# A change to a kernel

A Trainium2 kernel in raw Bass. Each change is traced through the code before it is run; then its result is given, and at the end why.

## The inputs

From the reference program:

~~~python
kernel_name = 'mk_decoder_postln_d2_seqx_r4_a55b09'
~~~

The reference program's inputs, by name, type and shape:

~~~text
x: float32 [4, 1024, 256]
ctx_1024: float32 [4, 77, 256]
L0_attn_rel_pos: float32 [1]
L0_attn_Wq: float32 [256, 256]
L0_attn_Wk: float32 [256, 256]
L0_attn_Wv: float32 [256, 256]
L0_attn_Wo: float32 [256, 256]
L0_xattn_W_out: float32 [256, 256]
L0_xattn_b_out: float32 [256]
L0_ffn_router_w: float32 [256, 64]
L0_ffn_router_b: float32 [64]
L0_ffn_w1: float32 [64, 256, 64]
L0_ffn_b1: float32 [64, 64]
L0_ffn_w2: float32 [64, 64, 256]
L0_ffn_b2: float32 [64, 256]
L0_ffn_sw1: float32 [2, 256, 512]
L0_ffn_sb1: float32 [2, 512]
L0_ffn_sw2: float32 [2, 512, 256]
L0_ffn_sb2: float32 [2, 256]
L1_attn_w_q: float32 [64, 256]
L1_attn_w_k: float32 [64, 256]
L1_attn_w_v: float32 [64, 256]
L1_attn_w_o: float32 [256, 64]
L1_attn_gate: float32 [1]
L1_attn_memory: float32 [64, 64]
L1_attn_memory_norm: float32 [64]
L1_xattn_W_q: float32 [256, 256]
L1_xattn_W_k: float32 [256, 256]
L1_xattn_W_v: float32 [256, 256]
L1_xattn_W_o: float32 [256, 256]
L1_xattn_b_o: float32 [256]
L1_ffn_router_w: float32 [8, 256]
L1_ffn_w_gate: float32 [8, 512, 256]
L1_ffn_w_up: float32 [8, 512, 256]
L1_ffn_w_down: float32 [8, 256, 512]
~~~

## The kernel

This version passes the check below. Parts that the changes do not touch are left out, as marked.

~~~python
from contextlib import ExitStack
import numpy as np
import concourse.bass as bass
from concourse import mybir
F32 = mybir.dt.float32
ALU = mybir.AluOpType
ACT = mybir.ActivationFunctionType
AX = mybir.AxisListType
P = 128
NB, SEQ, DM = 4, 1024, 256
NT = NB * SEQ
KC = DM // P
CTX = 77
XH, XD = 16, 16
VW = XD + 1
# ... lines 16 to 22 stand in the diff
E1, H1, K1 = 8, 512, 2
# ... lines 24 to 38 left out
        for job, ring in jobs:
# ... lines 40 to 43 left out
def take(nc, sems, name):
    sems.append(nc.alloc_semaphore(name))
    return sems[-1]
class Shared:
    def __init__(self, nc, sems):
        self.full = {k: take(nc, sems, f"full{k}") for k in ("w", 0, 1, 2, 3)}
        self.free = {k: take(nc, sems, f"free{k}") for k in ("w", 0, 1, 2, 3)}
        self.uses = {}
        self.dve_step, self.pool_step = Count(take(nc, sems, "dve_step")), Count(take(nc, sems, "pool_step"))
        self.turned, self.ready = take(nc, sems, "turned"), take(nc, sems, "ready")
# ... lines 54 to 56 left out
class SharedExperts:
    def __init__(self, nc, ctx, sems):
        def sb(name, shape):
            return ctx.enter_context(nc.sbuf_tensor(f"shared_{name}", shape, F32))
        self.wide = ctx.enter_context(nc.psum_tensor("wide", [P, 4, 512], F32))
        self.sw2, self.sw1 = sb("sw2", [P, UNITS, DM]), sb("sw1", [P, KC, ES * HS])
        self.sx, self.sh, self.sb1 = sb("sx", [P, 2, KC, NB * P]), sb("sh", [P, 2, NB * P]), sb("sb1", [P, UNITS])
        self.sw1_in, self.sw2_in, self.sb1_in = (take(nc, sems, f"shared_{n}_in") for n in ("sw1", "sw2", "sb1"))
        self.sx_in = [take(nc, sems, f"shared_sx_in{k}") for k in range(2)]
# ... lines 66 to 81 stand in the diff
            ins = nc.tensor.matmul(sp_h, self.sw1[:, c, u * P:(u + 1) * P], self.sx[:, s % 2, c], start=c == 0,
# ... lines 83 to 90 left out
    def outward(self, nc, pe, n, sp_y):
# ... lines 92 to 95 left out
        for b in range(NB):
            ins = nc.tensor.matmul(sp_y[b // 2][:, b % 2 * DM:(b % 2 + 1) * DM], self.sh[:, n % 2, b * P:(b + 1) * P],
                                   self.sw2[:, u], start=u == 0 and b % 2 == 0, stop=u == UNITS - 1,
# ... lines 99 to 104 stand in the diff
    def __call__(self, ins):
# ... lines 106 to 113 left out
        step = Step(pool, self.link)
# ... lines 115 to 131 left out
    for job in order:
# ... lines 133 to 144 left out
    for job in order:
        out.append(job)
        if job in behind:
# ... lines 148 to 152 left out
SEQUENCE0 = [
    ("wo", 1, 0), ("wo", 1, 1), ("put", 3, 0), ("v", 0, 0), ("v", 0, 1), ("ln1", 1, 0),
    ("wout", 2, 0), ("wout", 2, 1), ("cwt", 3, 0), ("put", 3, 1), ("qk", 0, 0), ("x1t", 1, 0), ("x1t", 1, 1),
# ... lines 156 to 170 stand in the diff
                    spare=None, route=None, block=None,
                    over=(), kept=(), late_on_pool=None, late_on_vector=None, units=None):
    first = layer == 0
    order = with_units(steady(SEQUENCE0)) if first else with_late(steady(SEQUENCE1))
    prep_jobs = [] if first else [(("key", b, 0), "narrow") for b in range(NB)]
    plan = Banks(prep_jobs + bank_jobs(order), {"wide": ["w"], "narrow": [0, 1, 2, 3]}, shared.uses)
# ... lines 177 to 183 stand in the diff
        def sem(name):
            return take(nc, sems, f"{name}_{layer}")
# ... lines 186 to 192 left out
        sel = sb("sel", [P, 4, CTX])
        causal = sb("causal", [P, P])
        keys = sb("keys", [P, NB, KC, 2 * CTX])
        vals = sb("vals", [CTX, NB, XH, 2 * XD])
# ... lines 197 to 214 left out
            peak_t = sb("peak_t", [P, TS])
        pt = sb("pt", [P, 2, XH * P])
        ctx_t = pt[:, 0, 0:NB * KC * CTX].rearrange("p (b c k) -> p b c k", b=NB, c=KC)
        att_t = sb("att_t", [P, KC, TS])
        rden = sb("rden", [P, XH])
        x2t = sb("x2t", [P, KC, TS])
# ... lines 221 to 225 left out
        before = sb("before", [P, P])
# ... lines 227 to 229 left out
        pages = sb("pages", [P, 2, E])
# ... lines 231 to 238 stand in the diff
        slot = sb("slot", [P, NB, K])
        if first:
            xt = units.sw2[:].rearrange("p (k c n) m -> p k c (n m)", k=2, c=KC)
            wqk = sb("wqk", [P, KC, 2 * DM])
            wv = sb("wv", [P, KC, DM])
            wo = sb("wo", [P, KC, DM])
            scale_qk = sb("scale_qk", [P, 4, P])
            decay_s = sb("decay_s", [P, 2])
# ... lines 247 to 250 left out
            sb2 = sb("sb2", [P, 2, DM])
            qk = units.sw1[:].rearrange("p c (a n) -> p (c a) n", a=2)
            v, kr = (units.sx[:, k].rearrange("p c (b n) -> p (c b) n", b=2) for k in range(2))
            prob = spare[:, 0:4096].rearrange("p (h n) -> p h n", h=2)
# ... lines 255 to 266 stand in the diff
        else:
            xt, qt = (units.sw2[:].rearrange("p (k c n) m -> p k c (n m)", k=2, c=KC)[:, k] for k in range(2))
            wlin = sb("wlin", [P, KC, 3, MEM])
            wo = sb("wo", [P, DM])
# ... lines 271 to 278 left out
            iota = sb("iota", [P, E])
# ... lines 280 to 289 stand in the diff
            combt = sb("combt", [P, 2 * P])
            x2 = units.sw1[:].rearrange("p k (b n) -> p k b n", b=NB)
# ... lines 292 to 300 left out
        x_in = [sem(f"x_in{k}") for k in range(2)]
        xt_in = [sem(f"xt_in{k}") for k in range(2)] if first else None
# ... lines 303 to 305 left out
        att_done = sem("att_done")
        x1b_done = sem("x1b_done")
        x2_done = sem("x2_done")
        state_done = sem("state_done") if first else None
        lg_done = sem("lg_done")
        ex_done = sem("ex_done")
        sent_rows = [sem(f"sent_rows{k}") for k in range(1 if first else 2)]
# ... lines 313 to 317 left out
            sent_cols = sem("sent_cols")
            sent_place, sent_cw = sem("sent_place"), sem("sent_cw")
# ... lines 320 to 324 left out
        def filled(eng, job):
            k, use = plan.place[job]
            eng.wait_ge(full[k], use + 1)
            return psum[k]
        def emptied(eng, job):
            k, use = plan.place[job]
            eng.wait_ge(free[k], use + 1)
        def empties(ins, job):
            ins.then_inc(free[plan.place[job][0]], 1)
# ... lines 334 to 369 left out
        def begin_here(eng):
            for of_before, count in over:
                eng.wait_ge(of_before, count)
# ... lines 373 to 389 stand in the diff
                sp.dma_start(dst_ap, src_ap).then_inc(consts_soon, 16)
# ... lines 391 to 394 left out
            load_t(1)
# ... lines 396 to 402 stand in the diff
                                 zero[:].unsqueeze(1).broadcast_to([P, CLEAR * R0 // P, DM])).then_inc(blank[k], 16)
                if n == 1:
                    sp.dma_start(units.sb1[:], d["sb1"]).then_inc(units.sb1_in, 16)
# ... lines 406 to 412 stand in the diff
                    sp.wait_ge(x1b_done, n)
                    load(n + 1)
# ... lines 415 to 424 stand in the diff
                    load_t(n + 2)
                if n == STEPS - 1:
                    filled(sp, ("v", n, 1))
                    filled(sp, ("qk", n, 3))
                    sp.dma_start(units.sw2[:], d["sw2"].rearrange("e (c p) n -> p (e c) n", p=P)).then_inc(units.sw2_in, 16)
                    filled(sp, ("up", n, 0))
# ... lines 431 to 437 stand in the diff
# ... lines 438 to 440 left out
                    sp.dma_start(route[n - 2, 0], place[:].rearrange("p b e -> p (b e)")).then_inc(sent_place, 16)
            for n in range(0 if first else STEPS + 3):
# ... lines 443 to 447 left out
                if 2 <= n < STEPS:
                    filled(sp, ("x1t", n - 2, 0))
                    filled(sp, ("x1t", n - 2, 1))
                    sp.wait_ge(x1b_done, n - 1)
# ... lines 452 to 462 stand in the diff
        def _(pool):
            step = Step(pool, shared.pool_step)
# ... lines 465 to 526 left out
        def _(act):
# ... lines 528 to 535 left out
            for job in order:
# ... lines 537 to 546 left out
                if stage in ("x0t", "x1t", "x2t"):
# ... lines 548 to 554 stand in the diff
# ... lines 555 to 558 left out
                    empties(nc.scalar.activation(grow[:, 1], ps[:], ACT.Relu), job)
                if stage == "lv":
# ... lines 561 to 567 stand in the diff
                if stage == "q":
                    move(qt[:, p], filled(act, job)[:], job)
                if stage == "mt":
# ... lines 571 to 577 stand in the diff
# ... lines 578 to 586 left out
                if stage == "ln2":
                    act.wait_ge(rstd[1], i + 1)
                    if not first and i >= 2:
                        act.wait_ge(scattered[i % 2], 16 * NB * K1 * (i // 2))
                        act.wait_ge(sent_rows[i % 2], 16 * (i // 2))
# ... lines 592 to 596 left out
        def _(dve):
# ... lines 598 to 619 left out
            if not first:
                for n in range(LATE, LATE + 3):
# ... lines 622 to 628 stand in the diff
# ... lines 629 to 637 left out
            def lay_out():
# ... lines 639 to 645 left out
                if not first:
# ... lines 647 to 650 left out
                    make(nc.vector.tensor_reduce(small[:, 3:4], mem_norm[:], AX.X, ALU.add))
# ... lines 652 to 658 stand in the diff
# ... lines 659 to 674 left out
            for job in order:
# ... lines 676 to 680 left out
                if stage == "res":
                    dve.wait_ge(x1_done, NB * (i + 1))
                    nc.vector.tensor_tensor(x1b[:, i % ahead], x[:, i % 2], bout[:].unsqueeze(1).broadcast_to([P, NB, DM]),
                                            ALU.add).then_inc(x1b_done, 1)
# ... lines 685 to 689 left out
                if stage == "ret":
                    ps = filled(dve, job)
                    empties(nc.vector.tensor_tensor(
                        prob[:, p].rearrange("p (m n) -> p m n", n=P), ps[:].rearrange("p r (m n) -> p (r m) n", n=P),
                        causal[:].unsqueeze(1).broadcast_to([P, 16, P]), ALU.mult), job)
# ... lines 695 to 710 stand in the diff
# ... lines 711 to 718 left out
                if stage == "num":
# ... lines 720 to 731 left out
                    nc.vector.tensor_tensor(comb[:, p:NB:2], part[:, p, 0], part[:, p, 1], ALU.add)\
# ... lines 733 to 743 stand in the diff
# ... lines 744 to 760 left out
                if stage == "pv":
                    ps = filled(dve, job)
# ... lines 763 to 779 stand in the diff
# ... lines 780 to 876 left out
        def _(pe):
# ... lines 878 to 885 left out
            def quarter(r):
                return slice(32 * r, 32 * (r + 1))
            def toks(b):
                return slice(b * P, (b + 1) * P)
# ... lines 890 to 892 left out
            else:
                pe.wait_ge(consts, CONSTS)
                for b in range(NB):
# ... lines 896 to 900 left out
# ... lines 901 to 909 stand in the diff
                if first and job == ("wo", 0, 0):
# ... lines 911 to 921 left out
                if stage in ("tri", "num") or (stage == "wo" and not first):
                    if p:
                        continue
                    outs = [take_bank((stage, i, h)) for h in range(2)]
# ... lines 926 to 937 stand in the diff
# ... lines 938 to 957 left out
                if stage == "mix":
                    emptied(pe, ("v", i, p))
                    emptied(pe, ("ret", i, p))
                    pe.wait_ge(state_done, i + 1)
# ... lines 962 to 1022 left out
                if stage == "tri":
                    pe.wait_ge(sig_done, i + 1)
                    for b in range(2):
                        for h in range(2):
                            lanes = slice(h * MEM, (h + 1) * MEM)
                            ins = mm(outs[h][:, b * P:(b + 1) * P], sig[lanes, 1, b], sig[lanes, 0, b], start=True,
                                     stop=True)
# ... lines 1030 to 1045 stand in the diff
                                     start=False, stop=True, skip_group_check=True)
# ... lines 1047 to 1056 stand in the diff
                    for b in range(2):
# ... lines 1058 to 1060 left out
                if stage == "wo" and not first:
                    emptied(pe, ("ct", i, 0))
                    for b in range(2):
                        for h in range(2):
                            lanes = slice(h * MEM, (h + 1) * MEM)
# ... lines 1066 to 1075 left out
                if stage == "mx":
# ... lines 1077 to 1080 left out
                        emptied(pe, ("q", i, 1))
# ... lines 1082 to 1088 stand in the diff
                    for b in range(NB):
                        ins = tr(out[:, toks(b)], peak[:, b], ident[:])
# ... lines 1091 to 1117 stand in the diff
# ... lines 1118 to 1140 left out
                if stage == "b2":
                    emptied(pe, ("cwt", i, 0))
                    for bb in range(2):
                        ins = mm(out[:, bb * DM:(bb + 1) * DM], cwt[:, toks(2 * p + bb)], b2[:], start=True, stop=True)
# ... lines 1145 to 1151 stand in the diff
        return ([(sent_rows[k], 16 * len(range(k, STEPS, 2))) for k in range(2)] + [(slot_done, STEPS)],
# ... lines 1153 to 1204 left out
def feed_phase(nc, sems, shared_sems, d, w1, w_in, lists, page_ends, results, slots, weights, last_x2, last_slots, src, src_t, dst,
# ... lines 1206 to 1208 left out
    QUADS, NX, NW1, NW2, NY, NG, NA = QUADS0, 3, 2, 3, 2, 4, 2
    order = feed_order()
    with ExitStack() as ctx:
        def sb(name, shape, dt=F32):
            return ctx.enter_context(nc.sbuf_tensor(f"e_{name}", shape, dt))
        def sem(name):
            return take(nc, sems, f"e_{name}")
        def bank(name):
            return ctx.enter_context(nc.psum_tensor(f"e_{name}", [P, 512], F32))
# ... lines 1218 to 1221 left out
        acc = [spare[:, n:n + NB * DM].rearrange("p (b n) -> p b n", b=NB) for n in (5120, 7168)]
        base = spare[:, 4096:5120].rearrange("p (b n) -> p b n", b=NB)
# ... lines 1224 to 1236 left out
        xt = sb("xt", [P, 2, 2, 2, KC, P])
# ... lines 1238 to 1247 left out
        turned = shared_sems.turned
        x_in = [sem(f"x_in{n}") for n in range(NX)]
# ... lines 1250 to 1254 left out
        base_in, base_sent = sem("base_in"), sem("base_sent")
        acc_in = [sem(f"acc_in{k}") for k in range(NA)]
# ... lines 1257 to 1263 left out
        stored = [sem(f"stored{k}") for k in range(NA)]
        ready = shared_sems.ready
        loads2 = [(ident[:], d["ident"]), (tile_no[:], d["tile_no"].rearrange("p b k -> p (b k)"))]
        for h in range(2):
# ... lines 1268 to 1275 stand in the diff
        def rows_of(dram, j):
            return dram[4 * j * R0:4 * (j + 1) * R0, :].rearrange("(h a p) n -> p h a n", h=2, a=2)
        def scale(pool, s):
            pool.wait_ge(mv_done, s + 1)
            nc.gpsimd.tensor_tensor(mv[:, s % 2, :, 2], mv[:, s % 2, :, 1], eps[:], ALU.add).then_inc(ve_done, 1)
            pool.wait_ge(ve_done, s + 1)
# ... lines 1282 to 1293 stand in the diff
                for n in range(NY):
# ... lines 1295 to 1301 left out
            if c:
                shared_sems.rest(pool)
# ... lines 1304 to 1310 left out
        def add_up(dve, n):
            s, k = n // K0, n % K0
            if k == 0:
                dve.wait_ge(acc_in[s % NA], 16 * (s // NA + 1))
# ... lines 1315 to 1358 left out
        def _(sp):
            def load_quad(j):
                if j >= NX:
                    sp.wait_ge(x_full, j - NX + 1)
                sp.dma_start(x[:, j % NX], rows_of(lists, j)).then_inc(x_in[j % NX], 16)
            def store_quad(j):
                sp.wait_ge(y_done, j + 1)
                sp.dma_start(rows_of(results, j), y[:, j % NY]).then_inc(sent[j % NY], 16)
# ... lines 1367 to 1376 stand in the diff
            begin_here(sp)
# ... lines 1378 to 1383 left out
            shared = 2
# ... lines 1385 to 1604 left out
        over = [(sent[n], 16 * len(range(n, QUADS, NY))) for n in range(NY)] + [(base_sent, 16 * STEPS)]
# ... lines 1606 to 1608 left out
    at = {}
# ... lines 1610 to 1630 left out
def gated_phase(nc, sems, shared, d, wg, wu, w_in, lists, page_ends, results, slots, weights, src, dst, block, over,
# ... lines 1632 to 1634 left out
    NX, NY, NG, NA, NW = 3, 3, 4, 3, 3
    UNITS1 = STEPS * NB
    order = gated_order()
    with ExitStack() as ctx:
        def sb(name, shape, dt=F32):
            return ctx.enter_context(nc.sbuf_tensor(f"d_{name}", shape, dt))
        def sem(name):
            return take(nc, sems, f"d_{name}")
        def bank(name):
            return ctx.enter_context(nc.psum_tensor(f"d_{name}", [P, 512], F32))
        gp, up = [wide[:, k] for k in range(2)], [wide[:, 2 + k] for k in range(2)]
# ... lines 1646 to 1654 left out
        xt = sb("xt", [P, 2, KC, P])
# ... lines 1656 to 1660 left out
        acc = sb("acc", [P, NA, NB, DM])
# ... lines 1662 to 1668 left out
        x_in = [sem(f"x_in{k}") for k in range(NX)]
# ... lines 1670 to 1675 left out
        acc_in = [sem(f"acc_in{k}") for k in range(NA)]
        got = [sem(f"got{k}") for k in range(NG)]
        summed, mv_done, ve_done, rstd = sem("summed"), sem("mv_done"), sem("ve_done"), sem("rstd")
# ... lines 1679 to 1685 stand in the diff
        def page(dram, T):
            return dram[T * R1:(T + 1) * R1, :]
        @block.sync
        def _(sp):
            def load(T):
                if T >= NX:
                    sp.wait_ge(x_full, T - NX + 1)
                sp.dma_start(x[:, T % NX], page(lists, T)).then_inc(x_in[T % NX], 16)
# ... lines 1694 to 1700 stand in the diff
# ... lines 1701 to 1710 left out
            for kind, n in order:
# ... lines 1712 to 1718 left out
                if kind == "out":
                    s, b = n // NB, n % NB
# ... lines 1721 to 1727 stand in the diff
# ... lines 1728 to 1730 left out
        def _(pool):
            begin_here(pool)
            nc.gpsimd.memset(half[:], -0.5)
            nc.gpsimd.memset(eps[:], LN_EPS).then_inc(shared.ready, 1)
            pool.wait_ge(shared.ready, 2)
# ... lines 1736 to 1746 left out
            def scale(u):
                pool.wait_ge(mv_done, u + 1)
                nc.gpsimd.tensor_tensor(mv[:, u % 4, 2:3], mv[:, u % 4, 1:2], eps[:], ALU.add).then_inc(ve_done, 1)
# ... lines 1750 to 1887 left out
def decoder(nc, a, out):
    def scratch(name, shape):
        return nc.dram_tensor(name, shape, F32, kind="Internal").ap()
    res1, res1_t = scratch("res1", [NT, DM]), scratch("res1_t", [DM, NT])
    lists0, results0 = scratch("lists0", [ROWS0, DM]), scratch("results0", [ROWS0, DM])
    mid = scratch("mid", [NT, DM])
    route0 = scratch("route0", [STEPS, 2, P, NB * E0])
    res2 = scratch("res2", [NT, DM])
    layer0 = {k: a[k] for k in ("ident", "head_mask", "causal", "ctx_t", "ctx", "decay_q", "decay_s", "block_mask", "before",
                                "ones_sq")}
    layer0.update(wq=a["L0_wq"], wk=a["L0_wk"], wv=a["L0_wv"], wo=a["L0_wo"], wout=a["L0_wout"], bout=a["L0_bout"],
                  router=a["L0_router"], router_b=a["L0_router_b"], b2=a["L0_b2"], sb2=a["L0_sb2"],
                  sw1=a["L0_sw1"], sw2=a["L0_sw2"], sb1=a["L0_sb1"])
    layer1 = {k: a[k] for k in ("ident", "head_mask", "ctx_t", "causal", "iota", "before", "ones_sq")}
    layer1.update(wq1=a["L1_mq"], wk1=a["L1_mk"], wv1=a["L1_mv"], wo1=a["L1_mo"], gate=a["L1_gate"],
                  memory=a["L1_memory"], mem_norm=a["L1_norm"], mem_norm_rows=a["L1_norm_rows"],
                  wq=a["L1_wq"], wk=a["L1_wk"], wv=a["L1_wv"], wout=a["L1_wout"], bout=a["L1_bout"],
                  router=a["L1_router"])
    with ExitStack() as ctx:
        big = ctx.enter_context(nc.sbuf_tensor("big", [P, 4 * 4096], F32))
        sems = []
        w_in = ctx.enter_context(nc.semaphore("w_in"))
        page_ends0 = ctx.enter_context(nc.sbuf_tensor("page_ends0", [P, STEPS, E0], F32))
        slots0 = ctx.enter_context(nc.sbuf_tensor("slots0", [P, NB, STEPS, K0], mybir.dt.uint32))
        weights0 = ctx.enter_context(nc.sbuf_tensor("weights0", [P, NB, STEPS, K0], F32))
# ... lines 1913 to 1917 left out
        def load_layer0(sp, n):
            sp.dma_start(as_cols[0], a["L0_w1"].rearrange("(c p) n -> p c n", p=P)).then_inc(w_in, 16)
        def load_layer1(sp, n):
# ... lines 1921 to 1923 left out
        shared = Shared(nc, sems)
        shared.rest = Rest(nc, ctx, shared.pool_step)
# ... lines 1926 to 1932 stand in the diff
                nc, sems, shared, dict(w2=a["L0_w2"], b1=a["L0_b1"], ident=a["ident"], tile_no=a["dest"]), as_cols[0], w_in, lists0, page_ends0, results0,
# ... lines 1934 to 1940 stand in the diff
                        lists0, page_ends1, results0, slots1, weights1, res2, out,
                        block, over, put_before, experts.wide)
def shape_constants():
    gamma = 1.0 - 2.0 ** (-5.0 - np.arange(RH))
    at = np.arange(P)
# ... lines 1946 to 2001 left out
~~~

## The check

Each version is built for the chip and then run in the instruction-level simulator with its race detector on. The run must end, and the outputs must be finite and agree with the reference within bounds. A version can fail by a data race, a semaphore race, a deadlock, NaN or inf, wrong values, a read of memory that it has not written, or a refusal by the build. The simulator fills memory that was never written with NaN and refuses most reads of bytes that still belong to an earlier tile. The race detector takes semaphore waits and drains, with what follows from them, as order. Queue order serves between TensorE's matmuls and transposes, except in the row-tile case below; on another engine it does not order a compute instruction's write after an earlier compute instruction's read, whatever the distance. It also counts as data races, when nothing orders them, two engines on one PSUM bank and 32-partition quadrant, reads included; two matmuls from different row tiles of one tiling mode into one bank and quadrant; and two Pool instructions in which different Q7 cores both read or both write the same 16 partitions, the cores being counted from each operand's start partition. A wait on an engine's compute instruction covers its earlier compute instructions. Most reads of SBUF or PSUM bytes last written under another tensor's name are refused, padding included.

## Change 1, to the kernel above

~~~diff
--- before.py
+++ after.py
@@ -16,7 +16,9 @@
 QH = 4 * CTX
 RH, RD = 8, 32
 MEM = 64
-STEPS = SEQ // P
+TS = NB * P
+STEPS = NT // TS
+TILES = SEQ // TS
 LN_EPS = 1e-5
 CLIP = 1e-6
 E0, H0, HS, ES = 64, 64, 512, 2
@@ -66,16 +68,14 @@
         self.full, self.done = take(nc, sems, "shared_full"), take(nc, sems, "shared_done")
         self.out_full = take(nc, sems, "shared_out_full")
     def load_rows(self, sp, src_t, s):
-        for b in range(NB):
-            at = b * SEQ + s * P
-            sp.dma_start(self.sx[:, s % 2, :, b * P:(b + 1) * P],
-                         src_t[:, at:at + P].rearrange("(c p) n -> p c n", p=P)).then_inc(self.sx_in[s % 2], 16)
+        sp.dma_start(self.sx[:, s % 2], src_t[:, s * TS:(s + 1) * TS].rearrange("(c p) n -> p c n", p=P))\
+            .then_inc(self.sx_in[s % 2], 16)
     def inward(self, nc, pe, n, sp_h):
         s, u = n // UNITS, n % UNITS
         if n == 0:
             pe.wait_ge(self.sw1_in, 16 * ES)
         if u == 0:
-            pe.wait_ge(self.sx_in[s % 2], 64 * (s // 2 + 1))
+            pe.wait_ge(self.sx_in[s % 2], 16 * (s // 2 + 1))
         if n:
             pe.wait_ge(self.done, n)
         for c in range(KC):
@@ -99,6 +99,8 @@
                                    skip_group_check=True)
         if u == UNITS - 1:
             ins.then_inc(self.out_full, 1)
+def rows_of_step(dram, i):
+    return dram[i * TS:(i + 1) * TS, :].rearrange("(j p) n -> p j n", p=P)
 class Step:
     def __init__(self, eng, link):
         self.eng, self.link = eng, link
@@ -156,15 +158,15 @@
     ("mx", 1, 0), ("ln2", 2, 0), ("qk", 0, 1), ("b2", 3, 0), ("b2", 3, 1), ("mx", 1, 1), ("res", 1, 0), ("put", 3, 2),
     ("qk", 0, 2), ("x2t", 2, 0), ("x2t", 2, 1), ("mx", 1, 2), ("put", 3, 3), ("qk", 0, 3), ("mx", 1, 3), ("put", 3, 4),
     ("kt", 0, 0), ("ret", 0, 0), ("kt", 0, 1), ("put", 3, 5), ("mt", 1, 0), ("rt", 2, 0), ("put", 3, 6), ("put", 3, 7),
-    ("sc", 1, 0), ("mix", 0, 0), ("top", 2, 0), ("ret", 0, 1), ("pv", 1, 0), ("sc", 1, 1), ("mix", 0, 1), ("up", 0, 0),
+    ("up", 0, 0), ("sc", 1, 0), ("mix", 0, 0), ("top", 2, 0), ("ret", 0, 1), ("pv", 1, 0), ("sc", 1, 1), ("mix", 0, 1),
     ("rank", 2, 0), ("sc", 1, 2), ("pv", 1, 1), ("sc", 1, 3), ("pv", 1, 2), ("pv", 1, 3),
 ]
 SEQUENCE1 = [
-    ("kvt", 1, 0), ("mt", 3, 0), ("wo", 2, 0), ("wo", 2, 1), ("sc", 3, 0), ("ln2", 4, 0), ("num", 1, 0), ("num", 1, 1),
+    ("kvt", 1, 0), ("mt", 3, 0), ("wo", 2, 0), ("wo", 2, 1), ("up", 1, 0), ("sc", 3, 0), ("ln2", 4, 0), ("num", 1, 0), ("num", 1, 1),
     ("rank", 5, 0), ("sc", 3, 1), ("x2t", 4, 0), ("ln1", 2, 0), ("x2t", 4, 1), ("pv", 3, 0), ("sc", 3, 2), ("pv", 3, 1),
     ("put", 5, 0), ("x1t", 2, 0), ("x1t", 2, 1), ("rt", 4, 0), ("top", 4, 0), ("sc", 3, 3), ("pv", 3, 2), ("q", 2, 0),
     ("pv", 3, 3), ("q", 2, 1), ("x0t", 0, 0), ("x0t", 0, 1), ("mx", 2, 0), ("wout", 3, 0), ("mx", 2, 1), ("lqk", 0, 0),
-    ("up", 1, 0), ("sig", 0, 0), ("mx", 2, 2), ("lv", 0, 0), ("ct", 1, 0), ("tri", 0, 0), ("tri", 0, 1), ("mx", 2, 3),
+    ("sig", 0, 0), ("mx", 2, 2), ("lv", 0, 0), ("ct", 1, 0), ("tri", 0, 0), ("tri", 0, 1), ("mx", 2, 3),
     ("wout", 3, 1),
 ]
 def attention_phase(nc, sems, shared, layer, d, src, src_t, dst, dst_t, experts, prefetch, lists, slots, weights, page_ends,
@@ -177,7 +179,6 @@
     score_scale = 1.0 if first else float(XD) ** -0.5
     E = experts
     R, K = (R0, K0) if first else (R1, K1)
-    TS = NB * P
     with ExitStack() as ctx:
         def sb(name, shape, dt=F32):
             return ctx.enter_context(nc.sbuf_tensor(f"{name}_{layer}", shape, dt))
@@ -231,8 +232,8 @@
         base = sb("base", [P, E])
         book = sb("book", [P, 4, E])
         late = sb("late", [P, NB, E])
-        turned = None if first else sb("turned", [P, 2 * KC * P])
-        ratio = None if first else sb("ratio", [P, KC * P])
+        turned = None if first else sb("turned", [P, TS])
+        ratio = None if first else sb("ratio", [P, TS])
         chosen = sb("chosen", [P, NB, E])
         counts = sb("counts", [P, NB + 1, E])
         place = sb("place", [P, NB, E])
@@ -255,12 +256,12 @@
             z2 = [spare[:, n:n + 1024].rearrange("p (b n) -> p b n", b=NB) for n in (7168, 6144)] + z2
             zero = sb("zero", [P, DM])
             ctx_rows = spare[0:CTX, 4096:4096 + NB * DM].rearrange("k (b n) -> k b n", b=NB)
-            total = sb("total", [P, NB, 2, RD])
+            total = sb("total", [P, TILES * NB + 1, 2, RD])
             state = sb("state", [P, NB, 2, 4, RD])
             ot = sb("ot", [P, KC, TS])
             x2s = sb("x2s", [P, NB, DM])
             rest = sb("rest", [P, NB, E])
-            turned, ratio = sb2[:].rearrange("p a n -> p (a n)"), rest[:].rearrange("p b e -> p (b e)")
+            turned, ratio = sb2[:].rearrange("p a n -> p (a n)"), sb("ratio", [P, TS])
             cw = sb("cw", [P, NB, E])
             cwt = sb("cwt", [E, TS])
             qt = x1t
@@ -280,10 +281,10 @@
             grow = sb("grow", [P, 2, 512])
             sig = sb("sig", [P, 2, 2, P])
             vt = sb("vt", [P, 2 * P])
-            sigk = sb("sigk", [P, NB, MEM])
+            sigk = sb("sigk", [P, NB, 2, MEM])
             v = sb("v", [P, NB, MEM + 1])
             tri = sb("tri", [P, 2, 2, P])
-            state = sb("state", [P, 2, 2 * (MEM + 1)])
+            state = sb("state", [P, TILES * NB, 2 * (MEM + 1)])
             den = sb("den", [P, 2, 3, 4])
             part = sb("part", [P, 2, 2, 2, MEM])
             comb = sb("comb", [P, NB, MEM])
@@ -373,17 +374,15 @@
         @block.sync
         def _(sp):
             def load(i):
-                span = slice(i * P, (i + 1) * P)
                 if kept:
                     of_rows, count = kept[i]
                     sp.wait_ge(of_rows, count)
-                sp.dma_start(x[:, i % 2], src[:, span, :].rearrange("b s n -> s b n")).then_inc(x_in[i % 2], 16)
+                sp.dma_start(x[:, i % 2], rows_of_step(src, i)).then_inc(x_in[i % 2], 16)
             def load_t(i):
-                span = slice(i * P, (i + 1) * P)
                 if first:
-                    for b in range(NB):
-                        sp.dma_start(xt[:, i % 2, :, b * P:(b + 1) * P],
-                                     src_t[b, :, span].rearrange("(c p) n -> p c n", p=P)).then_inc(xt_in[i % 2], 16)
+                    cols = slice(i % TILES * TS, (i % TILES + 1) * TS)
+                    sp.dma_start(xt[:, i % 2], src_t[i // TILES, :, cols].rearrange("(c p) n -> p c n", p=P))\
+                        .then_inc(xt_in[i % 2], 16)
             begin_here(sp)
             load_t(0)
             for dst_ap, src_ap in soon:
@@ -396,7 +395,6 @@
             prefetch(sp, 0)
             if first:
                 sp.wait_ge(pool_ready, 3)
-            out_rows = dst.rearrange("(b s) n -> s b n", b=NB)
             for n in range(STEPS + 3 if first else 0):
                 for k, at in clearing(n):
                     sp.dma_start(lists[at * CLEAR * R0:(at + 1) * CLEAR * R0, :].rearrange("(p t) n -> p t n", p=P),
@@ -406,7 +404,7 @@
                 if 0 <= n - 3 < STEPS:
                     emptied(sp, ("b2", n - 3, 0))
                     emptied(sp, ("b2", n - 3, 1))
-                    sp.dma_start(out_rows[(n - 3) * P:(n - 2) * P], x2s[:]).then_inc(sent_rows[0], 16)
+                    sp.dma_start(rows_of_step(dst, n - 3), x2s[:]).then_inc(sent_rows[0], 16)
                 if 0 < n and n + 1 < STEPS:
                     filled(sp, ("x1t", n - 1, 0))
                     filled(sp, ("x1t", n - 1, 1))
@@ -415,10 +413,8 @@
                 if 0 <= n - 2 < STEPS:
                     emptied(sp, ("x2t", n - 2, 0))
                     emptied(sp, ("x2t", n - 2, 1))
-                    for b in range(NB):
-                        at = b * SEQ + (n - 2) * P
-                        sp.dma_start(dst_t[:, at:at + P].rearrange("(c p) n -> p c n", p=P),
-                                     x2t[:, :, b * P:(b + 1) * P]).then_inc(sent_cols, 16)
+                    sp.dma_start(dst_t[:, (n - 2) * TS:(n - 1) * TS].rearrange("(c p) n -> p c n", p=P), x2t[:])\
+                        .then_inc(sent_cols, 16)
                 if n + 2 < STEPS:
                     filled(sp, ("v", n, 1))
                     filled(sp, ("qk", n, 3))
@@ -431,7 +427,7 @@
                     for e in range(ES):
                         sp.dma_start(units.sw1[:, :, e * HS:(e + 1) * HS],
                                      d["sw1"][e].rearrange("(c p) n -> p c n", p=P)).then_inc(units.sw1_in, 16)
-                    sp.wait_ge(sent_cols, 64 * 2)
+                    sp.wait_ge(sent_cols, 16 * 2)
                     for k in range(2):
                         units.load_rows(sp, dst_t, k)
                 if 0 <= n - 2 < STEPS:
@@ -452,11 +448,11 @@
                     load(n)
                 if 0 <= i < STEPS:
                     sp.wait_ge(x2_done, NB * (i + 1))
-                    sp.dma_start(out_rows[i * P:(i + 1) * P], x2[:, i % 2]).then_inc(sent_rows[i % 2], 16)
+                    sp.dma_start(rows_of_step(dst, i), x2[:, i % 2]).then_inc(sent_rows[i % 2], 16)
             for k, done in enumerate(sent_rows):
                 sp.wait_ge(done, 16 * len(range(k, STEPS, len(sent_rows))))
             if first:
-                sp.wait_ge(sent_cols, 64 * STEPS)
+                sp.wait_ge(sent_cols, 16 * STEPS)
                 sp.wait_ge(sent_place, 16 * STEPS)
                 sp.wait_ge(sent_cw, 16 * STEPS)
         @block.gpsimd
@@ -548,7 +544,7 @@
                     out = {"x0t": xt, "x1t": x1t, "x2t": x2t}[stage]
                     ps = filled(act, job)
                     if stage == "x2t" and first and i:
-                        act.wait_ge(sent_cols, 64 * i)
+                        act.wait_ge(sent_cols, 16 * i)
                     move(out[:, :, p * 2 * P:(p + 1) * 2 * P].rearrange("p c (b n) -> p b c n", b=2),
                          ps[:].rearrange("p (b c n) -> p b c n", b=2, c=KC), job)
                 if stage == "lqk":
@@ -561,7 +557,8 @@
                     move(vt[:], filled(act, job)[:, 0:2 * P], job)
                 if stage == "kvt":
                     ps = filled(act, job)
-                    nc.scalar.activation(sigk[:], ps[:, 0:NB * MEM].rearrange("p (b n) -> p b n", b=NB), ACT.Copy)
+                    nc.scalar.activation(sigk[:], ps[:, 0:NB * MEM].rearrange("p (b n) -> p b n", b=NB).unsqueeze(2)
+                                         .broadcast_to([P, NB, 2, MEM]), ACT.Copy)
                     move(v[:, :, 0:MEM], ps[:, NB * MEM:].rearrange("p (b n) -> p b n", b=NB), job)
                 if stage == "ct":
                     move(combt[:], filled(act, job)[:, 0:2 * P], job)
@@ -571,7 +568,7 @@
                     move(peak_t[:], filled(act, job)[:], job)
                 if stage == "sc":
                     ps = filled(act, job)
-                    empties(nc.scalar.activation(pt[0:CTX, p % 2].rearrange("k (j n) -> k j n", j=4), ps[0:CTX],
+                    empties(nc.scalar.activation(pt[0:CTX, p % 2].rearrange("k (r n) -> k r n", r=4), ps[0:CTX],
                                                  ACT.Exp, scale=score_scale), job)
                 if stage == "rt":
                     act.wait_ge(lg_done, i + 1)
@@ -622,7 +619,6 @@
                     late_on_vector(dve, n)
             begin_here(dve)
             if first:
-                nc.vector.memset(state[:], 0.0).then_inc(state_done, 1)
                 make(nc.vector.memset(total[:], 0.0))
             else:
                 make(nc.vector.memset(state[:], 0.0))
@@ -652,7 +648,7 @@
                     make(nc.vector.tensor_scalar(small[:, 3:4], small[:, 3:4], CLIP, None, ALU.is_ge))
                     make(nc.vector.tensor_tensor(mixw[:, 1:2], small[:, 3:4], small[:, 2:3], ALU.mult))
                     make(nc.vector.tensor_copy(state[:, :, MEM + 1:], memory[:].unsqueeze(1)
-                                               .broadcast_to([P, 2, MEM + 1])))
+                                               .broadcast_to([P, TILES * NB, MEM + 1])))
                 for b in range(NB):
                     if first:
                         kin, vin = ctx_t[:, b], ctx_rows[:, b]
@@ -695,16 +691,19 @@
                 if stage == "up" and first:
                     ps = filled(dve, job)
                     added = ps[:, 0:NB * 2 * RD].rearrange("p (b g n) -> p b g n", b=NB, g=2)
-                    dve.wait_ge(state_done, i + 1)
-                    for g in range(2):
-                        ins = nc.vector.scalar_tensor_tensor(out=total[:, :, g], in0=total[:, :, g],
-                                                             scalar=decay_s[:, g:g + 1], in1=added[:, :, g],
-                                                             op0=ALU.mult, op1=ALU.add)
+                    at = i % TILES * NB
+                    for b in range(NB):
+                        for g in range(2):
+                            ins = nc.vector.scalar_tensor_tensor(out=total[:, at + b + 1, g], in0=total[:, at + b, g],
+                                                                 scalar=decay_s[:, g:g + 1], in1=added[:, b, g],
+                                                                 op0=ALU.mult, op1=ALU.add)
+                        if b < NB - 1:
+                            step(ins)
                     empties(ins, job)
                     emptied(dve, job)
                     for g in range(2):
                         ins = nc.vector.tensor_tensor(
-                            state[:, :, g], total[:, :, g].unsqueeze(2).broadcast_to([P, NB, 4, RD]),
+                            state[:, :, g], total[:, at:at + NB, g].unsqueeze(2).broadcast_to([P, NB, 4, RD]),
                             state_mask[:, g].unsqueeze(1).broadcast_to([P, NB, 4, RD]), ALU.mult)
                     ins.then_inc(state_done, 1)
                 if stage == "sig":
@@ -733,11 +732,14 @@
                         .then_inc(comb_done, 1)
                 if stage == "up" and not first:
                     ps = filled(dve, job)
-                    if i:
-                        emptied(dve, ("up", i - 1, 0))
-                    empties(nc.vector.tensor_tensor(state[:, :, 0:MEM + 1], state[:, :, 0:MEM + 1],
-                                                    ps[:, 0:2 * (MEM + 1)].rearrange("p (b n) -> p b n", b=2),
-                                                    ALU.add), job)
+                    at, n = i % TILES * NB, min(NB, TILES * NB - 1 - i % TILES * NB)
+                    for b in range(n):
+                        ins = nc.vector.tensor_tensor(state[:, at + b + 1, 0:MEM + 1], state[:, at + b, 0:MEM + 1],
+                                                      ps[:, b * (MEM + 1):(b + 1) * (MEM + 1)], ALU.add)
+                        if b < n - 1:
+                            step(ins)
+                    empties(ins, job)
+                    emptied(dve, job)
                 if stage == "wo":
                     dve.wait_ge(x_in[i % 2], 16 * (i // 2 + 1))
                     norm_sums(0, job, x[:, i % 2], x[:, i % 2])
@@ -763,17 +765,14 @@
                     empties(nc.vector.transpose(turned[:], ps[:]), job)
                     emptied(dve, job)
                     step(nc.vector.reciprocal(rden[:], turned[:].rearrange("p (g e) -> p g e", e=2 * XD)[:, :, XD]))
-                    if i or p:
-                        dve.wait_ge(att_done, NB * i + p)
-                    for h in range(2):
-                        ins = nc.vector.tensor_tensor(
-                            ratio[:].rearrange("p (c t h e) -> p h c t e", c=KC, t=4, h=2)[:, h],
-                            turned[:].rearrange("p (c h t e) -> p h c t e", c=KC, h=2, t=4)[:, h, :, :, 0:XD],
-                            rden[:].rearrange("p (c h t) -> p h c t", c=KC, h=2)[:, h].unsqueeze(3)
-                            .broadcast_to([P, KC, 4, XD]), ALU.mult)
-                    step(ins)
-                    nc.vector.transpose(att_t[:, :, p * P:(p + 1) * P], ratio[:].rearrange("p (c n) -> p c n", c=KC))\
-                        .then_inc(att_done, 1)
+                    c, h = p // 2, p % 2
+                    if h == 0 and i + c:
+                        dve.wait_ge(att_done, KC * i + c)
+                    step(nc.vector.tensor_tensor(ratio[:].rearrange("p (t h e) -> p t h e", h=2, e=XD)[:, :, h],
+                                                 turned[:].rearrange("p (t e) -> p t e", e=2 * XD)[:, :, 0:XD],
+                                                 rden[:].unsqueeze(2).broadcast_to([P, XH, XD]), ALU.mult))
+                    if h:
+                        nc.vector.transpose(att_t[:, c], ratio[:]).then_inc(att_done, 1)
                 if stage == "rt":
                     ps = filled(dve, job)
                     logits = ps[:, 0:NB * E].rearrange("p (b e) -> p b e", b=NB)
@@ -901,9 +900,7 @@
                     for c in range(KC):
                         ins = mm(out[0:CTX, DM:2 * DM], ctx_t[:, b, c], wv[:, c], start=c == 0, stop=c == KC - 1)
                     fills(ins, ("key", b, 0))
-            if first:
-                pe.wait_ge(state_done, 1)
-            else:
+            if not first:
                 pe.wait_ge(ready, READY)
             for job in order:
                 stage, i, p = job
@@ -926,12 +923,12 @@
                 else:
                     out = take_bank(job)
                 if stage == "qk":
-                    pe.wait_ge(xt_in[i % 2], 64 * (i // 2 + 1))
+                    pe.wait_ge(xt_in[i % 2], 16 * (i // 2 + 1))
                     for c in range(KC):
                         ins = mm(out[:], wqk[:, c, p * P:(p + 1) * P], xt[:, i % 2, c], start=c == 0, stop=c == KC - 1)
                     fills(ins, job)
                 if stage == "v":
-                    pe.wait_ge(xt_in[i % 2], 64 * (i // 2 + 1))
+                    pe.wait_ge(xt_in[i % 2], 16 * (i // 2 + 1))
                     for bb in range(2):
                         for c in range(KC):
                             ins = mm(out[:, bb * DM:(bb + 1) * DM], xt[:, i % 2, c, toks(2 * p + bb)], wv[:, c],
@@ -1030,16 +1027,15 @@
                             if b:
                                 fills(ins, (stage, i, h))
                 if stage == "num":
-                    if i:
-                        emptied(pe, ("up", i - 1, 0))
-                    emptied(pe, ("kvt", i, 0))
                     for h in range(2):
                         emptied(pe, ("tri", i, h))
-                    wide_n = 2 * (MEM + 1)
+                    emptied(pe, ("up", i, 0))
+                    wide_n, at = 2 * (MEM + 1), i % TILES * NB
                     for b in range(2):
                         for h in range(2):
                             lanes = slice(h * MEM, (h + 1) * MEM)
-                            mm(outs[h][:, b * wide_n:(b + 1) * wide_n], sig[lanes, 0, b], state[lanes, b], start=True,
+                            mm(outs[h][:, b * wide_n:(b + 1) * wide_n], sig[lanes, 0, b],
+                               state[lanes, at + 2 * b + h], start=True,
                                stop=False, skip_group_check=True)
                         for h in range(2):
                             ins = mm(outs[h][:, b * wide_n:b * wide_n + MEM + 1], tri[:, h, b], v[:, 2 * b + h],
@@ -1047,10 +1043,10 @@
                             if b:
                                 fills(ins, (stage, i, h))
                 if stage == "up" and not first:
-                    for b in range(2):
-                        for h in range(2):
-                            ins = mm(out[h * MEM:(h + 1) * MEM, b * (MEM + 1):(b + 1) * (MEM + 1)],
-                                     sigk[:, 2 * b + h], v[:, 2 * b + h], start=True, stop=True)
+                    emptied(pe, ("kvt", i, 0))
+                    for b in range(NB):
+                        ins = mm(out[:, b * (MEM + 1):(b + 1) * (MEM + 1)], sigk[:, b].rearrange("p h n -> p (h n)"),
+                                 v[:, b], start=True, stop=True)
                     fills(ins, job)
                 if stage == "ct":
                     pe.wait_ge(comb_done, 2 * (i + 1))
@@ -1082,7 +1078,7 @@
                     for c in range(KC):
                         for r in range(4):
                             ins = mm(out[:, r, c * 2 * CTX:(c + 1) * 2 * CTX], qt[quarter(r), c, toks(p)],
-                                     keys[quarter(r), p, c], start=True, stop=True)
+                                     keys[quarter(r), i // TILES, c], start=True, stop=True)
                     fills(ins, job)
                 if stage == "mt":
                     emptied(pe, ("mx", i, NB - 1))
@@ -1091,27 +1087,22 @@
                     fills(ins, job)
                 if stage == "sc":
                     emptied(pe, ("mt", i, 0))
-                    for n in range(4):
-                        c, h = n // 2, n % 2
-                        for r in range(4):
-                            mm(out[0:CTX, r, n * P:(n + 1) * P], keys[quarter(r), p, c, h * CTX:(h + 1) * CTX],
-                               qt[quarter(r), c, toks(p)], start=True, stop=False, skip_group_check=True)
-                        for r in range(4):
-                            ins = mm(out[0:CTX, r, n * P:(n + 1) * P], sel[quarter(r), n], peak_t[quarter(r), toks(p)],
-                                     start=False, stop=True, skip_group_check=True)
+                    c, h = p // 2, p % 2
+                    for r in range(4):
+                        mm(out[0:CTX, r], keys[quarter(r), i // TILES, c, h * CTX:(h + 1) * CTX], qt[quarter(r), c],
+                           start=True, stop=False)
+                    for r in range(4):
+                        ins = mm(out[0:CTX, r], sel[quarter(r), p], peak_t[quarter(r)], start=False, stop=True)
                     fills(ins, job)
                 if stage == "pv":
                     emptied(pe, ("sc", i, p))
-                    for c in range(KC):
-                        for h in range(2):
-                            at = (c * 2 + h) * P
-                            for r in range(4):
-                                of = (r * 4 + c * 2 + h) * P
-                                ins = mm(out[quarter(r), at:at + P], vals[:, p, c * 8 + 2 * r + h],
-                                         pt[0:CTX, p % 2, of:of + P], start=True, stop=True)
+                    c, h = p // 2, p % 2
+                    for r in range(4):
+                        ins = mm(out[quarter(r)], vals[:, i // TILES, c * 8 + 2 * r + h],
+                                 pt[0:CTX, p % 2, r * TS:(r + 1) * TS], start=True, stop=True)
                     fills(ins, job)
                 if stage == "wout":
-                    pe.wait_ge(att_done, NB * i + 2 * p + 2)
+                    pe.wait_ge(att_done, KC * (i + 1))
                     for bb in range(2):
                         for c in range(KC):
                             ins = mm(out[:, bb * DM:(bb + 1) * DM], att_t[:, c, toks(2 * p + bb)], wout[:, c],
@@ -1145,7 +1136,7 @@
                     fills(ins, job)
         if first:
             put_of = [(scattered[k], 16 * NB * K0 * len(range(k, STEPS - 1, 3))) for k in range(3)]
-            over = [(sent_rows[0], 16 * STEPS), (sent_cols, 64 * STEPS), (sent_place, 16 * STEPS),
+            over = [(sent_rows[0], 16 * STEPS), (sent_cols, 16 * STEPS), (sent_place, 16 * STEPS),
                     (sent_cw, 16 * STEPS), (slot_done, STEPS), put_of[2]]
             over += [(blank[k], 16 * len(blanks(k))) for k in range(STEPS)]
             return over, put_of[:2], (slot_done, STEPS)
@@ -1268,8 +1259,6 @@
             for q in range(2):
                 loads2.append((b1[h * H0:(h + 1) * H0, q], d["b1"][q * H0:(q + 1) * H0, :]))
         PLANNED = 8
-        by_step = src.rearrange("(b s) n -> s b n", b=NB)
-        out_by_step = dst.rearrange("(b s) n -> s b n", b=NB)
         def begin_here(eng):
             for of_before, count in over:
                 eng.wait_ge(of_before, count)
@@ -1282,12 +1271,12 @@
             nc.gpsimd.tensor_tensor(mv[:, s % 2, :, 3], mv[:, s % 2, :, 2], half[:], ALU.pow).then_inc(rstd, 1)
         def store(pool, s):
             pool.wait_ge(out_done, s + 1)
-            pool.dma_start(out_by_step[s * P:(s + 1) * P], acc[s % NA]).then_inc(stored[s % NA], 16)
+            pool.dma_start(rows_of_step(dst, s), acc[s % NA]).then_inc(stored[s % NA], 16)
         def load_base(pool, s):
             pool.wait_ge(base_sent, 16 * (s + 1))
             if s >= NA:
                 pool.wait_ge(stored[s % NA], 16 * (s // NA))
-            pool.dma_start(acc[s % NA], out_by_step[s * P:(s + 1) * P]).then_inc(acc_in[s % NA], 16)
+            pool.dma_start(acc[s % NA], rows_of_step(dst, s)).then_inc(acc_in[s % NA], 16)
         def gather(pool, c):
             s, k = c // K0, c % K0
             if k == 0:
@@ -1367,10 +1356,10 @@
             def load_rows(s):
                 if s:
                     sp.wait_ge(base_sent, 16 * s)
-                sp.dma_start(base, by_step[s * P:(s + 1) * P]).then_inc(base_in, 16)
+                sp.dma_start(base, rows_of_step(src, s)).then_inc(base_in, 16)
             def send_base(s):
                 sp.wait_ge(sy_used, s + 1)
-                sp.dma_start(out_by_step[s * P:(s + 1) * P], base).then_inc(base_sent, 16)
+                sp.dma_start(rows_of_step(dst, s), base).then_inc(base_sent, 16)
             def load_w2(h):
                 sp.dma_start(w2[h * H0:(h + 1) * H0, :, 0:DM], d["w2"].rearrange("(e p) n -> p e n", p=H0))\
                     .then_inc(w2_in, 16)
@@ -1679,7 +1668,6 @@
         out_done, stored = sem("out_done"), [sem(f"stored{k}") for k in range(NA)]
         loads = [(ident[:], d["ident"]), (tile_no[:], d["tile_no"].rearrange("p b k -> p (b k)"))]
         PLANNED = 6
-        by_step = src.rearrange("(b s) n -> s b n", b=NB)
         def begin_here(eng):
             for of_before, count in over:
                 eng.wait_ge(of_before, count)
@@ -1694,7 +1682,7 @@
             def load_base(s):
                 if s >= NA:
                     sp.wait_ge(stored[s % NA], 16 * NB * (s // NA))
-                sp.dma_start(acc[:, s % NA], by_step[s * P:(s + 1) * P]).then_inc(acc_in[s % NA], 16)
+                sp.dma_start(acc[:, s % NA], rows_of_step(src, s)).then_inc(acc_in[s % NA], 16)
             def store(T):
                 sp.wait_ge(y_done, T + 1)
                 sp.dma_start(page(results, T), y[:, T % NY]).then_inc(sent[T % NY], 16)
@@ -1721,7 +1709,7 @@
                     if b == 1 and s and s - 1 + NA < STEPS:
                         load_base(s - 1 + NA)
                     sp.wait_ge(out_done, n + 1)
-                    at = b * SEQ + s * P
+                    at = s * TS + b * P
                     sp.dma_start(dst[at:at + P, :], acc[:, s % NA, b]).then_inc(stored[s % NA], 16)
             for k in range(NA):
                 sp.wait_ge(stored[k], 16 * NB * len(range(k, STEPS, NA)))
@@ -1926,7 +1914,7 @@
         experts = SharedExperts(nc, ctx, sems)
         with nc.Block() as block:
             over, put_before, placed = attention_phase(
-                nc, sems, shared, 0, layer0, a["x"], a["x_t"], res1, res1_t, E0, load_layer0, lists0, slots0, weights0, page_ends0,
+                nc, sems, shared, 0, layer0, a["x"].rearrange("b s n -> (b s) n"), a["x_t"], res1, res1_t, E0, load_layer0, lists0, slots0, weights0, page_ends0,
                 halves[1], route0, block, units=experts)
             last_x2 = halves[1][:, 6144:7168].rearrange("p (b n) -> p b n", b=NB)
             over, kept, late_on_pool, late_on_vector = feed_phase(
@@ -1934,7 +1922,7 @@
                        slots0, weights0, last_x2, slots0[:, :, STEPS - 1], res1, res1_t, mid, halves[1], route0,
                        block, over, put_before, placed, sums_memory, experts)
             over, put_before = attention_phase(
-                nc, sems, shared, 1, layer1, mid.rearrange("(b s) n -> b s n", b=NB), None, res2, None, E1, load_layer1,
+                nc, sems, shared, 1, layer1, mid, None, res2, None, E1, load_layer1,
                         lists0, slots1, weights1, page_ends1, block=block, over=over, kept=kept,
                             late_on_pool=late_on_pool, late_on_vector=late_on_vector, units=experts)
             gated_phase(nc, sems, shared, dict(wd=a["L1_wd"], ident=a["ident"], tile_no=a["dest"]), as_cols[0], as_cols[1], w_in,
~~~

### Trace

1. The diff, hunk by hunk.
 - Constants: `TS = 512`, `STEPS = 4096/512 = 8` (as before), `TILES = 2`. A step becomes four consecutive tiles of one sequence.
 - `load_rows`, `inward`: one DMA into `sx[:, s % 2]`, wait 16 per use, was 64.
 - `rows_of_step`: new row helper.
 - `SEQUENCE0`: `("up", 0, 0)` moves ahead of `sc`, `mix` and `ret 1`. `SEQUENCE1`: `up` moves ahead of `num`.
 - Buffers: `turned`, `ratio` [P,512]; `total` [P,9,2,32]; `sigk` [P,4,2,64]; layer 1 `state` [P,8,130].
 - SP loads and stores: `xt_in`, `sent_cols` count 16 per step.
 - ACT: `kvt` broadcast, `sc` view. DVE: memset of `state` removed, `up` chains, `pv` works per (c, h), `att_done` counts 2 per step.
 - PE: initial `state_done` wait removed; `num`, `up`, `mx`, `sc`, `pv`, `wout` reindexed.
 - Feed and gated phases: `rows_of_step` replaces `by_step` and `out_by_step`; the final store uses `at = s * TS + b * P`.

2. Row layout and counts. `rows_of_step(dram, i)` gives rows 512i..512i+511 as [128, 4, 256], the shape of `x[:, i % 2]`. For layer 0, `src_t[i // 2, :, i % 2 * 512 ...]` holds the same tokens: step 3 is batch 1, columns 512..1023, and rows 1536..2047. `load_t` gives 16 per use of a slot and the waits ask `16 * (i // 2 + 1)`. `sent_cols` rises 16 per step; the printed waits ask 16*i, 32 and 16*8. The two `load_rows` reads cover steps 0 and 1, which is 32. In the gated phase, row `s*512 + b*128` matches `acc[:, s % NA, b]`. These agree.

3. Layer 0 `up` on DVE. Step 0: at = 0, writes `total[1..4]` from `total[0..3]`; step 1: at = 4, writes 5..8 from 4..7; step 2 starts again from `total[0]`, which only the memset writes, so it stays zero. Step 7 (at = 4) ends at index 8, inside 9. Are the chained reads ordered? `step(ins)` follows each b below 3 and covers g = 0 as well; after b = 3, `emptied(dve, job)` waits for the last. The state product then reads `total[at:at+4]`. This closes.

4. Layer 0 `state`, now without its memset. First writer is `up(0)` with `state_done` reaching 1; `mix(0)` waits `state_done >= 1`. Step i's `mix` waits i+1, given by `up(i)`. Could `up(i+1)` overwrite `state` while `mix(i, 1)` reads it? DVE waits `filled(dve, ("up", i+1, 0))`, a TensorE increment issued after `mix(i, 1)` in the sequence, and a wait on an engine's compute instruction covers its earlier compute instructions. Closed. Whether the moved PE `up` waits itself for `v` and `kr` stands in left-out lines.

5. What else leaned on `up` coming last in its step? On SP, at n = 7:
 `filled(sp, ("up", n, 0))`, then the DMAs into `units.sw1[:, :, e * HS:(e + 1) * HS]`, then `sp.wait_ge(sent_cols, 16 * 2)`, then `units.load_rows(sp, dst_t, k)` for k = 0, 1.
 The aliases are `qk = units.sw1[:]...` and `v, kr = (units.sx[:, k]... for k in range(2))`. So these DMAs overwrite `qk`, `v` and `kr` of layer 0's last step.
 Before the change `up` stood after `("mix", 0, 1)`, so its fill covered `ret(7, 0)`, `ret(7, 1)`, `mix(7, 0)` and `mix(7, 1)`. Now the order, all with lag 0, is `up`, `mix 0`, `ret 1`, `mix 1`. The fill of `up(7)` says nothing of the three jobs behind it.

6. Does another SP wait cover them? Earlier in n = 7 SP waits for `b2(4)` to be emptied, for `x1t(6)` to be filled, for `x2t(5)` to be emptied, and for `v(7, 1)` and `qk(7, 3)` to be filled. The last two come before `up(7)` in the PE order. `b2`, `x1t` and `x2t` belong to jobs of older steps and imply nothing of `mix(7)`: in the pass that holds `mix(7)` the lag 1 jobs belong to step 6, lag 2 to step 5, lag 3 to step 4, so each of them lies at or before that pass, and none is printed with a data dependence on `mix(7)`. `sent_cols >= 32` is met when step 1's columns have left, far earlier. Lines 427 to 437 are contiguous between the printed part and the hunk, so no hidden wait separates the fill of `up` from the `sw1` DMAs.

7. Who reads those bytes afterwards? `mix` begins with `emptied(pe, ("v", i, p))`, so it consumes `v`, which is `sx[:, 0]`; `load_rows(sp, dst_t, 0)` writes all of `sx[:, 0]`. `qk` holds the projected q and k needed by `ret` and by the state product of `mix`; the operand lines of those stages are left out, but `v` alone suffices. `mix(7, 0)` also waits `state_done >= 8`, which DVE gives after several chained operations behind the fill of `up(7)`, while SP proceeds straight from that fill. A DMA write to `v` and TensorE's read of it are therefore unordered. The Trainium skill's DMA page names the completion semaphore as the ordering a kernel author has; here the reader's completion is not awaited at all.

8. Layer 1 `up` and `num`. at = 0: n = 4, writes `state[1..4]`; at = 4: n = min(4, 3) = 3, writes 5..7. `num` reads `at + 2*b + h`, 0..3 or 4..7. `num` waits `emptied ("up", i, 0)`. The next DVE write waits on the fill of `up(i+1)`, issued by PE after `num(i)`. `up` output is 4*65 = 260 columns, within one bank; its stationary is 128 columns, so both lane halves receive the sum. `emptied(pe, ("kvt", i, 0))` moved into `up`, which precedes `num`. Closed.

9. `sc`, `pv`, `wout`. `sc` writes `out[0:CTX, r]`, 512 fp32 columns, one bank per row tile r, so different row tiles use different banks. `pv` writes quarter r at 512 columns. On DVE, h = 0 waits `att_done >= 2*i + c` before rewriting `ratio`, matching one transpose per c; h = 1 fills the interleaved rest after `step`. For (i = 3, p = 2): waits 7, given by six of older steps and one of c = 0. `wout` waits 2*(i+1). In both sequences `pv(i, 1)` is issued after the older step's `wout`, so `att_t` is free. This closes.

10. Space. `total` and `ratio` of layer 0 and `state`, `sigk`, `turned`, `ratio` of layer 1 grow by a few KiB; the total cannot be formed from the printed lines.

11. Weighing. The indices, counts and layer 1 chain hold. The moved `up` in `SEQUENCE0` weakens the one wait that guarded `units.sw1` and `units.sx` against reuse, and the missing order exists on every schedule, so the race detector should report it. Wrong values could follow from it, but the race comes first. The forecast is a data race between the shared-expert loads and the last step's `ret`/`mix` reads of `qk` and `v`.

Verdict before the run: it fails with a data race (chance of passing: 6 in 100).

### Result

The version failed with a data race.

~~~text
RaceCondition: Single-core race (core 0)
READ(shared_sw1) without proper synchronization with prior op WRITE(shared_sw1) that updates shared_sw1_in to 16, but this READ only waited on shared_sw1_in >= 0. The prior op is SDMA packets on HWDGE queue of SP (qSPDynamicHW) engines 0,1,2,3,4,5,6,7,8,9,10,11,12,13,14,15 (#76 on engine 0).
Prior Instruction I-194 :  SP DMACopy wait:S[full2]>=49 out=[dt.float32@shared_sw1_set:[[2048, 128], [1024, 2], [1, 512]]] in=[dt.float32@in_L0_sw1_set:[[512, 128], [65536, 2], [1, 512]]] queue=qSPDynamicHW mode=Copy oob_is_err=True cce_op=AluOpType.bypass single_packet=False ant_dge_precooked=True  update:S[shared_sw1_in]+=16
Current Instruction I-5727 :  PE Matmult wait:S[state_done_0]>=8 out=[dt.float32@bank3_0_set:[[512, 32], [1, 128]]] in=[dt.float32@shared_sw1_set:[[2048, 128], [1, 128]], dt.float32@state_0_set:[[1024, 128], [1, 32]]] start_tensor_calc=True stop_tensor_calc=False tile_size=(128, 32) tile_position=(0, 0) 
~~~

## Trying a fix

Step 5 found it. I-194 is the `units.sw1` load, released by `full2` >= 49, the fill of `up(7)`. I-5727, waiting `state_done_0` >= 8, is likely the state product of `mix(7, 0)` reading alias `qk`. SP must await `mix(7, 1)`, which also protects `units.sx`.

~~~diff
--- before.py
+++ after.py
@@ -424,5 +424,5 @@
                     filled(sp, ("qk", n, 3))
                     sp.dma_start(units.sw2[:], d["sw2"].rearrange("e (c p) n -> p (e c) n", p=P)).then_inc(units.sw2_in, 16)
-                    filled(sp, ("up", n, 0))
+                    filled(sp, ("mix", n, 1))
                     for e in range(ES):
                         sp.dma_start(units.sw1[:, :, e * HS:(e + 1) * HS],
~~~

`mix(7, 1)` is the last of `up`, `mix 0`, `ret 1`, `mix 1`, so its fill covers every TensorE read of `qk`, `v` and `kr`. The old wait stood behind the same jobs, so no deadlock is expected. The key relies on left-out lines filling `mix` under its own job, which is likely. The remaining risk is a fault in layer 1 or the expert phases that this race hid. Chance of passing: 84 in 100.

The patched version passed the check.

The pass confirms that `("mix", n, 1)` is a filled job, which the try could only call likely, and that the run meets no second fault. It does not show whether the reported load would have spoiled the outputs, and the patched version was not run on a chip. The patch cures the fault: both `sw1` loads and the following `load_rows` now start behind `mix(7, 1)`, as they did before the change. Moving only `("up", 0, 0)` back in `SEQUENCE0` would not do: `mix(i)` waits `state_done` >= i + 1, and with the memset of `state` gone that count comes only from `up(i)`, so TensorE would wait in `mix(0, 0)` for an `up(0)` that it has not issued.

## Why change 1 failed

The deciding rule comes from the check: a wait on an engine's compute instruction covers its earlier compute instructions, not its later ones. Before the change, `up(7)` was issued after `mix(7, 1)`, so its fill covered all readers of the aliased buffers.

A chip could be harmed too: the Trainium skill's architecture page calls unsynced concurrent access to the same memory a real hazard. Weights may replace `qk` before `mix` reads it (not run).

The trace in hindsight. Steps 5 and 6 decided it. Step 6 is false at "for `x1t(6)` to be filled": those waits stand under `if 0 < n and n + 1 < STEPS`, and at n = 7 that asks 8 < 8, so they do not run; the last such pass is n = 6, for `x1t(5)`. The finding stands without those waits. Step 7 rests on left-out operand lines for its `v` read; the run named the `qk` half that the step left open. The `sx` overwrite is likely but was not reported; the later wait in the patched version orders it as well. Step 10 is false in that layer 1's `turned` grows: `2 * KC * P` and `TS` are both 512, so its size is unchanged. It leaves the space total open, and the run reached the simulator, which settles that the build accepted it.

To carry over. When a job is moved earlier in an engine's issue order, find every wait on that job's completion that frees aliased buffers, and check that each reader of those buffers is still issued before it on that engine, or is awaited in another way.
